# A change to a kernel

A Trainium2 kernel in raw Bass. Each change is traced through the code before it is run; then its result is given, and at the end why.

## The inputs

From the reference program:

~~~python
kernel_name = 'mk_gnn_preln_d1_gnn_r32_0dda8d'
_drawn_inputs = setup_inputs
def setup_inputs(seed: int=0):
    np.random.seed(seed)
    _w = jnp.asarray
    def _rec_inputs():
        import jax
        import jax.numpy as jnp
        _gk = jax.random.key(seed)
        x = -0.0001006 + 1 * jax.random.normal(jax.random.fold_in(_gk, 1), (3125, 96), jnp.float32)
        _s = jax.random.randint(jax.random.fold_in(_gk, 2), (50000,), 0, 3125, jnp.int32)
        _d = jax.random.randint(jax.random.fold_in(_gk, 3), (50000,), 0, 3125, jnp.int32)
        _loop = jnp.arange(3125, dtype=jnp.int32)
        src = jnp.concatenate([_s, _d, _loop])
        dst = jnp.concatenate([_d, _s, _loop])
        _o = jnp.argsort(dst, stable=True)
        src = src[_o]
        dst = dst[_o]
        edge_attr_17 = jax.random.uniform(jax.random.fold_in(_gk, 11), (103125, 17), jnp.float32, 0.0, 1)
        return (x, src, dst, edge_attr_17)
    x, src, dst, edge_attr_17 = _rec_inputs()
    def _L0_gnn_setup():
        import jax, jax.numpy as jnp
        import numpy as np
        N = 50000
        E = 25000
        D = 96
        ED = 17
        key = jax.random.key(seed)
        ks = jax.random.split(key, 12)
        x = jax.random.normal(ks[0], (N, D), dtype=jnp.float32)
        edge_index = jax.random.randint(ks[1], (2, E), 0, N, dtype=jnp.int64)
        edge_attr = jax.random.uniform(ks[2], (E, ED), dtype=jnp.float32)
        s = 1.0 / np.sqrt(ED)
        W1 = jax.random.uniform(ks[3], (D, ED), jnp.float32, -s, s)
        b1 = jax.random.uniform(ks[4], (D,), jnp.float32, -s, s)
        s = 1.0 / np.sqrt(D)
        W2 = jax.random.uniform(ks[5], (D, D), jnp.float32, -s, s)
        b2 = jax.random.uniform(ks[6], (D,), jnp.float32, -s, s)
        Ws = jax.random.uniform(ks[7], (D, D), jnp.float32, -s, s)
        bs = jax.random.uniform(ks[8], (D,), jnp.float32, -s, s)
        Wn = jax.random.uniform(ks[9], (D, D), jnp.float32, -s, s)
        bn = jax.random.uniform(ks[10], (D,), jnp.float32, -s, s)
        return {'x': x, 'edge_index': edge_index, 'edge_attr': edge_attr, 'W1': W1, 'b1': b1, 'W2': W2, 'b2': b2, 'Ws': Ws, 'bs': bs, 'Wn': Wn, 'bn': bn}
    _L0_gnn_all = _L0_gnn_setup()
    _L0_gnn_in = {k: v for k, v in _L0_gnn_all.items() if k in ('W1', 'b1', 'W2', 'b2', 'Ws', 'bs', 'Wn', 'bn')}
    del _L0_gnn_all
    return {'x': x, 'src': src, 'dst': dst, 'edge_attr_17': edge_attr_17, 'L0_gnn_W1': _L0_gnn_in['W1'], 'L0_gnn_b1': _L0_gnn_in['b1'], 'L0_gnn_W2': _L0_gnn_in['W2'], 'L0_gnn_b2': _L0_gnn_in['b2'], 'L0_gnn_Ws': _L0_gnn_in['Ws'], 'L0_gnn_bs': _L0_gnn_in['bs'], 'L0_gnn_Wn': _L0_gnn_in['Wn'], 'L0_gnn_bn': _L0_gnn_in['bn']}
def setup_inputs(seed=0):
    import zlib
    import numpy as np
    out = dict(_drawn_inputs(seed))
    spreads = {}
    factors = {}
    for name, (base, spread) in spreads.items():
        noise = np.random.default_rng([zlib.crc32(name.encode()), seed]).standard_normal(out[name].shape)
        drawn = base * np.exp(spread * noise) if base else spread * noise
        out[name] = jnp.asarray(drawn.astype(out[name].dtype))
    for name, factor in factors.items():
        out[name] = (out[name] * factor).astype(out[name].dtype)
    return out
~~~

## The kernel

This version passes the check below. Parts that the changes do not touch are left out, as marked.

~~~python
import concourse.bass as bass
from concourse import mybir
from contextlib import ExitStack
N, D, ED, E = 3125, 96, 17, 103125
P = 128
TILE = P
BLOCK = 4
HALF = 4
HTILES = BLOCK * HALF
UNIT = 2 * HALF
TILES = -(-E // TILE)
BLOCKS = -(-TILES // BLOCK)
UNITS = BLOCKS // UNIT
REST = BLOCKS - UNITS * UNIT
HALVES = -(-BLOCKS // HALF)
TPAD = HALVES * HTILES
PADS = TPAD * TILE - E
BPAD = HALVES * HALF
PEG = (3, 3)
BANKS = 3
SLOTS = 2 * BLOCK
UPEG = sum(PEG)
PMAX = max(PEG)
WIN = 32
SWEEP = 512
SWEEPS = -(-N // SWEEP)
AGGW = SWEEPS * SWEEP
NP = 125
NC = N // NP
OWN_S, CHUNK_S, FINAL_S, STORE_S = 2, 4, 6, 7
LIMS = -(-(BLOCKS + UNIT) // UNIT)
CHUNKS = [(0, 9), (9, 17), (17, NC)]
SHARES = [(5, 3, 1), (3, 4, 1), (4, 3, 1)]
assert [sum(n) for n in SHARES] == [c1 - c0 for c0, c1 in CHUNKS]
NPARTS = 3
A_PART = [0, 0, 0, 1, 1, 1, 2]
W_PART = [0, 1, 2, 0, 1, 2, 0]
KA = len(A_PART) * ED
KS = KA + NPARTS
KP = P
assert AGGW >= N + WIN and KS <= P and 0 < REST <= HALF and TILES - UNITS * UNIT * BLOCK <= HTILES - PMAX
PICKS = PMAX * TILE
PICKS_LATE = 3
def peg_before(u, k):
    return UPEG * u + (0 if k else -PEG[0])
def peg_slices(k):
    work = [(j, c) for j in range(PEG[k]) for c in range(NC)]
    return [work[q * len(work) // HALF:(q + 1) * len(work) // HALF] for q in range(HALF)]
def peg_slot(k, q, slot):
    part = peg_slices(k)[q]
    return part[slot * len(part) // SLOTS:(slot + 1) * len(part) // SLOTS]
def peg_ends(k, q):
    return [j for j, c in peg_slices(k)[q] if c == NC - 1]
def peg_bank(k, j):
    return (j + k * PEG[0]) % BANKS
def peg_reuse(k, j):
    order = [peg_bank(a, b) for a in range(2) for b in range(PEG[a])] * 2
    at = UPEG + j + k * PEG[0]
    return next(d for d in range(1, at) if order[at - d] == order[at])
def gnn_layer(nc, x, src, src_rows, dst, attr, attr_rows, w1, w1_part, b1, w2, ws, wn, out):
    fp32, bf16, fp16, i32 = (mybir.dt.float32, mybir.dt.bfloat16, mybir.dt.float16, mybir.dt.int32)
    ALU = mybir.AluOpType
    ACT = mybir.ActivationFunctionType
    AX = mybir.AxisListType
    x_v = x.rearrange("(p c) f -> p c f", p=NP)
    x_rows = x.rearrange("(c p) f -> p c f", p=NP)
    h_dram = nc.dram_tensor("h_rows", [N, D], fp32, kind="Internal").ap()
    h_v = h_dram.rearrange("(p c) f -> p c f", p=NP)
    with ExitStack() as ctx:
        def sb(name, shape, dt=fp32):
            return ctx.enter_context(nc.sbuf_tensor(name, shape, dt))
        def sem(name):
            return ctx.enter_context(nc.semaphore(name))
        def bank(name, dt=fp32):
            return ctx.enter_context(nc.psum_tensor(name, [P, 2048 // mybir.dt.size(dt)], dt))
# ... lines 76 to 113 left out
        first = sb("first", [P, 1])
# ... lines 115 to 119 left out
        srcx = [sb(f"srcx{k}", [NP, PICKS], fp16) for k in range(2)]
        pick = [sb(f"pick{k}", [NP, NC, PICKS], bf16) for k in range(2)]
        nat = [sb(f"nat{k}", [P, HTILES, ED]) for k in range(2)]
        nat_r = sb("nat_r", [P, HTILES, ED])
        stack = [sb(f"stack{k}", [P, HTILES, KP], bf16) for k in range(2)]
        stackT = [sb(f"stackT{k}", [KP, HTILES, TILE], bf16) for k in range(2)]
        g_sb = [sb(f"gathered{k}", [P, HTILES, D]) for k in range(2)]
        r_sb = [sb(f"relu{k}", [D + 1, BLOCK * TILE]) for k in range(2)]
        msg = [sb(f"msg{k}", [P, BLOCK, D]) for k in range(2)]
        hot = [sb(f"hot{k}", [P, BLOCK, WIN]) for k in range(2)]
        idx_one = sb("idx_one", [P, 1], i32)
        dst_one = sb("dst_one", [P, 1])
        nat_one = sb("nat_one", [P, ED])
# ... lines 133 to 139 left out
        w_in, dst_in, h_out = (sem(n) for n in ("w_in", "dst_in", "h_out"))
# ... lines 141 to 152 left out
        idx_in = [sem(f"idx_in{k}") for k in range(2)]
        srcb_in = [sem(f"srcb_in{k}") for k in range(2)]
        nat_in = [sem(f"nat_in{k}") for k in range(2)]
        stackT_in = [sem(f"stackT_in{k}") for k in range(2)]
        srcx_done, pick_done, ahi_done, ar_done, amid_done, stack_done = (
            sem(n) for n in ("srcx_done", "pick_done", "ahi_done", "ar_done", "amid_done", "stack_done"))
        gathered = [sem(f"gathered_in{s}") for s in range(UNIT)]
        l1_done, relu_done, l2_done, msg_done = (
            sem(n) for n in ("l1_done", "relu_done", "l2_done", "msg_done"))
        hot_done, scat_done, agg_done = (sem(n) for n in ("hot_done", "scat_done", "agg_done"))
        peg_done, evac_done = sem("peg_done"), sem("evac_done")
        row_io, early_done, early_sum = (sem(n) for n in ("row_io", "early_done", "early_sum"))
        own_done, chunk_done, fin_ps, fin_done = (sem(n) for n in ("own_done", "chunk_done", "fin_ps", "fin_done"))
        m_chunk, m_fin, m_out = (sem("m_" + n) for n in ("chunk", "fin", "out"))
# ... lines 167 to 169 left out
        block = ctx.enter_context(nc.Block())
        def known(i):
            return isinstance(i, int)
        def wait_count(eng, s, count):
            if not (known(count) and count < 1):
                eng.wait_ge(s, count)
        def landed(u, s):
            if known(u) and u < 0:
                return 0
            k, q = s // HALF, s % HALF
            each = max(0, min(BLOCK, HTILES - PEG[k] - q * BLOCK))
            first = BLOCK if k == 0 else each
            if known(u) and u == UNITS:
                each_last = max(0, min(BLOCK, TILES - (UNITS * UNIT + s) * BLOCK))
                return 16 * (first + each * (UNITS - 1) + each_last)
            return 16 * first + 16 * each * u
        def flag_on(eng):
            eng.wait_ge(flag_ready, 1)
            return eng.value_load(misfits[0:1, 0:1], min_val=0, max_val=TPAD * TILE)
        NODE_TASKS = -(-NC // 4)
        assert NODE_TASKS <= 2 * HALF
        ps_count = ps_g[peg_bank(1, 2)][0:1, 0:1]
        ps_fin = ps_l2[(FINAL_S - 1) % 2][0:NP, BLOCK * D:(BLOCK + 1) * D]
# ... lines 193 to 196 left out
        def _(sp):
            for q, (c0, c1) in enumerate(CHUNKS):
                sp.dma_start(x_sb[0:112, c0:c1], x_v[0:112, c0:c1]).then_inc(x_in[q], 16)
                sp.dma_start(x_sb[112:NP, c0:c1], x_v[112:NP, c0:c1]).then_inc(x_in[q], 16)
            def load_attr(u, k):
                h = 2 * u + k
                wait_count(sp, ar_done, h - 1)
                sp.dma_start(nat[k][:, :, :], attr[h]).then_inc(nat_in[k], 16)
            def load_half(u, k):
                h = 2 * u + k
                load_attr(u, k)
                wait_count(sp, srcx_done, h - 1)
                if not (known(u) and h == 0):
                    last_tiles = src_rows[bass.ds(h * HTILES + HTILES - PMAX, PMAX), :]
                    sp.dma_start(srcb[k][:, :], last_tiles.rearrange("t e -> (t e)").unsqueeze(0)
                                 .broadcast_to([NP, PICKS])).then_inc(srcb_in[k], 16)
                for q in range(HALF):
                    wait_count(sp, gathered[HALF * k + q], landed(u - 1, HALF * k + q))
                    sp.nop(nofuse=True)
                sp.dma_start(idx_sb[k][:, :], src[h]).then_inc(idx_in[k], 16)
            def transpose(u, k):
                h = 2 * u + k
                sp.wait_ge(stack_done, h + 1)
                sp.nop(nofuse=True)
                wait_count(sp, l1_done, HALF * (h - 1))
                sp.nop(nofuse=True)
                sp.dma_start_transpose(stackT[k][:, :, :], stack[k][:, :, :].rearrange("p t f -> p (t f)")
                                       ).then_inc(stackT_in[k], 16)
            sp.dma_start(dst_sb[:, :], dst).then_inc(dst_in, 16)
            load_half(0, 0)
            for t, w in ((w1_sb, w1), (w1_pick, w1_part), (b1_sb, b1), (w2_sb, w2), (ws_sb, ws), (wn_sb, wn)):
                sp.dma_start(t[:, :], w).then_inc(w_in, 16)
            load_half(0, 1)
            for q, (c0, c1) in enumerate(CHUNKS):
                for part in (h_dve, h_act, h_pool):
                    sp.wait_ge(part, q + 1)
                sp.dma_start(h_v[0:112, c0:c1], h_sb[0:112, c0:c1]).then_inc(h_out, 16)
                sp.dma_start(h_v[112:NP, c0:c1], h_sb[112:NP, c0:c1]).then_inc(h_out, 16)
            sp.dma_start(x_sb[0:112, :], x_rows[0:112, :]).then_inc(row_io, 16)
            sp.dma_start(x_sb[112:NP, :], x_rows[112:NP, :]).then_inc(row_io, 16)
            transpose(0, 0)
            for k in range(2):
                transpose(k, 1 - k)
                load_half(1, k)
            with sp.Fori(1, UNITS - 1) as u:
                transpose(u, 1)
                load_half(u + 1, 0)
                transpose(u + 1, 0)
                load_half(u + 1, 1)
            transpose(UNITS - 1, 1)
            load_half(UNITS, 0)
            load_attr(UNITS, 1)
            transpose(UNITS, 0)
            flag = flag_on(sp)
            sp.wait_ge(fin_done, NC)
            sp.dma_start(out[(NC - 1) * NP:NC * NP, :], fin_sb[:, :]).then_inc(row_io, 16)
            sp.wait_ge(row_io, 32 + 16 * NC)
            with sp.If(flag > 0):
                def load_tile(t):
                    wait_count(sp, m_gather, 16 * t)
                    sp.dma_start(idx_one[:, :], src_rows[bass.ds(t, 1), :].rearrange("t p -> p t")
                                 ).then_inc(m_idx, 16)
                    wait_count(sp, m_t, t)
                    sp.dma_start(nat_one[:, :], attr_rows[bass.ds(t * TILE, TILE), :]).then_inc(m_nat, 16)
                load_tile(0)
                with sp.Fori(1, TILES) as t:
                    load_tile(t)
                with sp.Fori(0, NC) as c:
                    sp.wait_ge(m_out, c + 1)
                    sp.dma_start(out[bass.ds(c * NP, NP), :], fin_sb[:, :]).then_inc(row_io, 16)
                sp.wait_ge(row_io, 32 + 32 * NC)
        @block.gpsimd
        def _(pool):
            pool.memset(ones[:, :], 1.0).then_inc(ones_set, 1)
            pool.iota(diff[:, :], [[1, P]], base=0, channel_multiplier=-1).then_inc(iota_set, 1)
            pool.iota(first_i[:, :], [[1, 1]], base=0, channel_multiplier=NC).then_inc(iota_set, 1)
            pool.iota(iota_i[:, :], [[1, SWEEP]], base=0, channel_multiplier=0).then_inc(iota_set, 1)
            pool.iota(lim_i[:, :], [[NP, LIMS], [0, UNIT]], base=-NP, channel_multiplier=0).then_inc(iota_set, 1)
            pool.memset(aggT[:, :], 0.0).then_inc(agg_zero, 1)
            def gather(u, k, tiles):
                pool.wait_ge(idx_in[k], 16 * u + 16)
                wait_count(pool, msg_done, HALF * (2 * u + k - 1))
                pool.nop(nofuse=True)
                for j in range(tiles):
                    pool.indirect_dma_start(
                        g_sb[k][:, j, :], None, h_dram[:, :],
                        bass.IndirectOffsetOnAxis(ap=idx_sb[k][:, j:j + 1], axis=0)
                    ).then_inc(gathered[HALF * k + j // BLOCK], 16)
            pool.wait_ge(scale_done, 1)
            for q, (c0, c1) in enumerate(CHUNKS):
                p0 = c1 - SHARES[q][2]
# ... lines 288 to 290 left out
                last.then_inc(p_step, 1)
                pool.wait_ge(p_step, q + 1)
                nc.gpsimd.tensor_scalar(h_sb[:, p0:c1, :], tmp_n[:, p0:c1, :], 0.0, None,
                                        ALU.max).then_inc(h_pool, 1)
            pool.wait_ge(h_out, 32 * len(CHUNKS))
            gather(0, 0, HTILES)
            gather(0, 1, HTILES - PEG[1])
            with pool.Fori(1, UNITS) as u:
                gather(u, 0, HTILES - PEG[0])
                gather(u, 1, HTILES - PEG[1])
            gather(UNITS, 0, TILES - UNITS * UNIT * BLOCK)
            with pool.If(flag_on(pool) > 0):
                pool.wait_ge(msg_done, BLOCKS)
                def gather_tile(t):
                    wait_count(pool, m_msg, t)
                    pool.wait_ge(m_idx, 16 * t + 16)
                    pool.nop(nofuse=True)
                    pool.indirect_dma_start(
                        g_sb[0][:, 0, :], None, h_dram[:, :],
                        bass.IndirectOffsetOnAxis(ap=idx_one[:, :], axis=0)).then_inc(m_gather, 16)
                gather_tile(0)
                with pool.Fori(1, TILES) as t:
                    gather_tile(t)
        @block.scalar
        def _(act):
            a = nc.scalar
            act.wait_ge(eps_set, 1)
            a.activation(eps[:, 1:2], eps[:, 0:1], ACT.Sqrt)
            act.wait_ge(var_done, 1)
            a.activation(stat[:, 5, :], stat[:, 4, :], ACT.Sqrt, bias=eps[0:NP, 0:1],
                         scale=1.0 / D).then_inc(std_done, 1)
            act.wait_ge(shift_done, 1)
            for (c0, c1), (dve_cols, act_cols, _) in zip(CHUNKS, SHARES):
                for c in range(c0 + dve_cols, c0 + dve_cols + act_cols):
                    last = a.activation(h_sb[:, c, :], x_sb[:, c, :], ACT.Relu, bias=stat[:, 0, c:c + 1],
                                        scale=stat[:, 3, c:c + 1])
                last.then_inc(h_act, 1)
            act.wait_ge(w_in, 96)
            a.copy(w1_hi[:, :], w1_sb[:, :]).then_inc(whi_done, 1)
            act.wait_ge(wr_done, 1)
            a.copy(w1_mid[:, :], w1_r[:, :]).then_inc(wmid_done, 1)
            def attr_hi(u, k):
                act.wait_ge(nat_in[k], 16 * u + 16)
                wait_count(act, stackT_in[k], 16 * u)
                a.copy(stack[k][:, :, 0:3 * ED].rearrange("p t (n f) -> p t n f", n=3),
                       nat[k][:, :, :].unsqueeze(2).broadcast_to([P, HTILES, 3, ED])).then_inc(ahi_done, 1)
            def attr_mid(u, k):
                act.wait_ge(ar_done, 2 * u + k + 1)
                a.copy(stack[k][:, :, 3 * ED:6 * ED].rearrange("p t (n f) -> p t n f", n=3),
                       nat_r[:, :, :].unsqueeze(2).broadcast_to([P, HTILES, 3, ED])).then_inc(amid_done, 1)
            def relu(u, s):
                b = UNIT * u + s
                act.wait_ge(l1_done, b + 1)
                wait_count(act, l2_done, b - 1)
                a.activation(r_sb[s % 2][0:D, :], ps_l1[s % 2][0:D, :], ACT.Relu).then_inc(relu_done, 1)
            def own_copy(c):
                act.wait_ge(l2_done, UNIT * c + FINAL_S)
                a.copy(own_chunk[:, :], hT[:, bass.ds(c * NP, NP)]).then_inc(own_done, 1)
            def store(c):
                act.wait_ge(fin_done, c + 1)
                act.dma_start(out[bass.ds(c * NP, NP), :], fin_sb[:, :]).then_inc(row_io, 16)
            def node_evacuate(i):
                act.wait_ge(node_ps, i + 1)
                n = min(4, NC - 4 * i)
                a.copy(hT_v[:, 4 * i:4 * i + n, :],
                       ps_g[i % 2][0:D, 0:n * NP].rearrange("p (c n) -> p c n", c=n)).then_inc(node_sb, 1)
            def turn(u, s, last=False):
                k, q = s // HALF, s % HALF
                early = known(u) and u == 0 and s < HALF
                if early:
                    node_evacuate(2 * s)
                relu(u, s)
                if q == 2 and not last:
                    attr_hi(u + 1, k)
                if q == 3 and not last:
                    attr_mid(u + 1, k)
                if early and 2 * s + 1 < NODE_TASKS:
                    node_evacuate(2 * s + 1)
                if s == OWN_S and not (known(u) and u == 0):
                    own_copy(u - 1)
                if s == STORE_S and not (known(u) and u == 0):
                    store(u - 1)
            for k in range(2):
                attr_hi(0, k)
                attr_mid(0, k)
            for s in range(UNIT):
                if s == 1:
                    act.wait_ge(h_dve, len(CHUNKS))
                    act.wait_ge(h_pool, len(CHUNKS))
                    a.copy(h_part[:, :, 0], h_sb[:, :, :]).then_inc(hhi_done, 1)
                if s == 3:
                    act.wait_ge(hr_done, 1)
                    a.copy(h_part[:, :, 1], tmp_n[:, :, :]).then_inc(hmid_done, 1)
                turn(0, s)
            act.wait_ge(node_sb, NODE_TASKS)
            act.wait_ge(own_rows, 1)
            with act.Fori(1, UNITS) as u:
                for s in range(UNIT):
                    turn(u, s)
            for s in range(REST):
                turn(UNITS, s, last=True)
            own_copy(NC - 1)
            with act.If(flag_on(act) > 0):
                def tile_step(t):
                    act.wait_ge(m_t, t + 1)
                    wait_count(act, m_l1, t)
                    a.copy(natT_one[:, :], one_t).then_inc(m_copy, 1)
                    act.wait_ge(m_l1, t + 1)
                    wait_count(act, m_l2, t)
                    a.activation(r_sb[0][0:D, 0:TILE], one_l1, ACT.Relu,
                                 bias=b1_sb[:, 0:1]).then_inc(m_relu, 1)
# ... lines 402 to 405 left out
        def _(pe):
            mm = nc.tensor.matmul
            pe.wait_ge(ones_set, 1)
            pe.wait_ge(dstf_ready, 1)
            mm(ps_l2[0][:, 0:BPAD], ones[0:1, :], dstf[0:1, 0:TPAD:BLOCK], start=True, stop=True).then_inc(base_ps, 1)
            pe.wait_ge(const_rows, 4)
            pe.wait_ge(idents, 1)
# ... lines 413 to 415 left out
            def node_task(i):
                wait_count(pe, node_sb, i - 1)
                for c in range(min(4, NC - 4 * i)):
                    last = nc.tensor.transpose(ps_g[i % 2][0:D, c * NP:(c + 1) * NP], h_sb[:, 4 * i + c, :],
                                               ident[0:NP, 0:NP])
                last.then_inc(node_ps, 1)
            def final(c):
                pe.wait_ge(own_done, c + 1)
                mm(ps_fin, own_chunk[:, :], ws_sb[:, :], start=True, stop=False)
                pe.wait_ge(chunk_done, c + 1)
                mm(ps_fin, agg_chunk[:, :], wn_sb[:, :], start=False, stop=True).then_inc(fin_ps, 1)
            def layer1(u, s):
                b = UNIT * u + s
                k, q = s // HALF, s % HALF
                if q == 0:
                    pe.wait_ge(stackT_in[k], 16 * u + 16)
                wait_count(pe, relu_done, b - 1)
                mm(ps_l1[s % 2][0:D, :], w1_s[:, :],
                   stackT[k][0:KS, q * BLOCK:(q + 1) * BLOCK, :].rearrange("k t e -> k (t e)"),
                   start=True, stop=True).then_inc(l1_done, 1)
            def layer2(u, s, j):
                b = UNIT * u + s
                if j == 0:
                    pe.wait_ge(relu_done, b + 1)
                    wait_count(pe, msg_done, b - 1)
                    if s == FINAL_S - 1 and not (known(u) and u == 0):
                        final(u - 1)
                last = mm(ps_l2[s % 2][:, j * D:(j + 1) * D], r_sb[s % 2][:, j * TILE:(j + 1) * TILE],
                          w2_sb[:, :], start=True, stop=True)
                if j == BLOCK - 1:
                    last.then_inc(l2_done, 1)
            def scatter(u, s, j):
                b = UNIT * u + s
                if j == 0:
                    pe.wait_ge(msg_done, b + 1)
                    pe.wait_ge(hot_done, b + 1)
                    wait_count(pe, agg_done, b)
                last = mm(ps_ag[0:D, 0:WIN], msg[s % 2][:, j, :], hot[s % 2][:, j, :],
                          start=(j == 0), stop=(j == BLOCK - 1))
                if j == BLOCK - 1:
                    last.then_inc(scat_done, 1)
            def gather(u, s, slot):
                k, q = s // HALF, s % HALF
                if q == 0 and slot == 0:
                    pe.wait_ge(pick_done, 2 * u + k + 1)
                for j, c in peg_slot(k, q, slot):
                    ps = ps_g[peg_bank(k, j)]
                    if c == 0:
                        wait_count(pe, evac_done, peg_before(u, k) + j - peg_reuse(k, j) + 1)
                    at = PMAX - PEG[k] + j
                    last = mm(ps[:, 0:NPARTS * D], pick[k][:, c, at * TILE:(at + 1) * TILE],
                              h_part[:, c].rearrange("p n f -> p (n f)"), start=(c == 0), stop=(c == NC - 1))
                    if c == NC - 1:
                        last.then_inc(peg_done, 1)
            def turn(u, s, last=False):
                early = known(u) and u == 0 and s < HALF
                if early:
                    node_task(2 * s)
                layer1(u, s)
                for j in range(BLOCK):
                    if not (known(u) and UNIT * u + s < 1):
                        layer2(*((u, s - 1) if s >= 1 else (u - 1, s + UNIT - 1)), j)
                    if not (early or last):
                        gather(u, s, j)
                for j in range(BLOCK):
                    if not (known(u) and UNIT * u + s < 2):
                        scatter(*((u, s - 2) if s >= 2 else (u - 1, s + UNIT - 2)), j)
                    if not (early or last):
                        gather(u, s, BLOCK + j)
                if early and 2 * s + 1 < NODE_TASKS:
                    node_task(2 * s + 1)
# ... lines 487 to 537 left out
        def _(dve):
            v = nc.vector
            steps = [0]
            def step(ins):
                steps[0] += 1
                ins.then_inc(v_step, 1)
                dve.wait_ge(v_step, steps[0])
# ... lines 545 to 567 left out
            for (c0, _), (dve_cols, _, _) in zip(CHUNKS, SHARES):
# ... lines 569 to 572 left out
                step(last)
                v.tensor_scalar(h_sb[:, c0:c1, :], tmp_n[:, c0:c1, :], 0.0, None, ALU.max).then_inc(h_dve, 1)
            dve.wait_ge(iota_set, 4)
            v.tensor_scalar(ident[:, :], diff[:, :], 0.0, None, ALU.is_equal).then_inc(idents, 1)
            v.tensor_copy(first[:, :], first_i[:, :]).then_inc(srcx_done, 1)
            v.tensor_copy(iota_f[:, :], iota_i[:, :]).then_inc(pick_done, 1)
            v.tensor_copy(lim[:, :], lim_i[:, :]).then_inc(early_done, 1)
            dve.wait_ge(dst_in, 16)
            v.tensor_copy(dstf[:, :], dst_sb[:, :]).then_inc(dstf_ready, 1)
            dve.wait_ge(base_ps, 1)
            v.tensor_scalar(base_b[:, :], ps_l2[0][:, 0:BPAD], 0.0, None, ALU.max).then_inc(base_read, 1)
            dve.wait_ge(base_read, 1)
            step(v.tensor_copy(base_i[:, :], base_b[0:1, :]))
# ... lines 586 to 595 left out
            def attr_r(u, k):
                h = 2 * u + k
                dve.wait_ge(ahi_done, h + 1)
                wait_count(dve, amid_done, h)
                wait_count(dve, stack_done, h)
                v.tensor_tensor(nat_r[:, :, :], nat[k][:, :, :], stack[k][:, :, 0:ED],
                                ALU.subtract).then_inc(ar_done, 1)
            def attr_lo(u, k):
                h = 2 * u + k
                dve.wait_ge(amid_done, h + 1)
                v.tensor_tensor(stack[k][:, :, 6 * ED:7 * ED], nat_r[:, :, :], stack[k][:, :, 3 * ED:4 * ED],
                                ALU.subtract).then_inc(stack_done, 1)
            def src_offsets(u, k):
                h = 2 * u + k
                dve.wait_ge(srcb_in[k], 16 * (u + k))
                wait_count(dve, pick_done, h - 1)
                v.tensor_scalar(srcx[k][:, :], srcb[k][:, :], first[0:NP, 0:1], None,
                                ALU.subtract).then_inc(srcx_done, 1)
                dve.wait_ge(srcx_done, h + 1)
            def picks(u, k, q, part):
                h = 2 * u + k
                if q == 0 and part == 0:
                    wait_count(dve, peg_done, peg_before(u - 1, k) + PEG[k])
                cols = slice((PMAX - PEG[k]) * TILE, PICKS)
                c0, c1 = NC * q // HALF, NC * (q + 1) // HALF
                mid = c1 - PICKS_LATE
                for c in range(mid, c1) if part else range(c0, mid):
                    last = v.tensor_scalar(pick[k][:, c, cols], srcx[k][:, cols], float(c), None, ALU.is_equal)
                if q == HALF - 1 and part:
                    last.then_inc(pick_done, 1)
            def message(u, s):
                b, k, q = UNIT * u + s, s // HALF, s % HALF
                dve.wait_ge(l2_done, b + 1)
                dve.wait_ge(gathered[s], landed(u, s))
                if q == HALF - 1:
                    wait_count(dve, evac_done, peg_before(u, k) + PEG[k])
                wait_count(dve, scat_done, b - 1)
                if s == FINAL_S - 1 and not (known(u) and u == 0):
                    finish(u - 1)
                v.tensor_tensor(msg[s % 2][:, :, :],
                                ps_l2[s % 2][:, 0:BLOCK * D].rearrange("p (j f) -> p j f", j=BLOCK),
                                g_sb[k][:, q * BLOCK:(q + 1) * BLOCK, :], ALU.mult).then_inc(msg_done, 1)
            def evacuate(u, k, j):
                dve.wait_ge(peg_done, peg_before(u, k) + j + 1)
                wait_count(dve, msg_done, HALF * (2 * u + k))
                v.tensor_reduce(g_sb[k][:, HTILES - PEG[k] + j, :],
                                ps_g[peg_bank(k, j)][:, 0:NPARTS * D].rearrange("p (n f) -> p f n", n=NPARTS),
                                AX.X, ALU.add).then_inc(evac_done, 1)
            def one_hot(u, s):
                b = UNIT * u + s
                wait_count(dve, scat_done, b - 1)
                v.tensor_tensor(hot[s % 2][:, :, :],
                                local[:, bass.ds(b * BLOCK, BLOCK)].unsqueeze(2).broadcast_to([P, BLOCK, WIN]),
                                iota_f[:, 0:WIN].unsqueeze(1).broadcast_to([P, BLOCK, WIN]),
                                ALU.is_equal).then_inc(hot_done, 1)
            def window(u, s):
                return dve.value_load(base_i[0:1, bass.ds(UNIT * u + s, 1)], min_val=0, max_val=N - 1)
            def aggregate(u, s, at):
                b = UNIT * u + s
                dve.wait_ge(scat_done, b + 1)
                wait_count(dve, agg_done, b)
                win = aggT[:, bass.ds(at, WIN)]
                v.tensor_tensor(win, win, ps_ag[0:D, 0:WIN], ALU.add).then_inc(agg_done, 1)
            def turn(u, s, last=False):
                k, q = s // HALF, s % HALF
                nu, nk = (u, 1) if s < HALF else (u + 1, 0)
                pu, ps = (u, s - 1) if s else (u - 1, UNIT - 1)
                qu, qs = (u, s - 2) if s >= 2 else (u - 1, s + UNIT - 2)
                adds = not (known(u) and UNIT * u + s < 2)
                before = not (known(u) and UNIT * u + s == 0)
                more = not last and not (known(u) and u == UNITS)
                eu, ek, eq = (u, k, q - 1) if q else (u, 0, HALF - 1) if k else (u - 1, 1, HALF - 1)
                if q == 0:
                    for j in peg_ends(ek, eq) if not known(eu) or 0 < 2 * eu + ek else []:
                        evacuate(eu, ek, j)
                if before:
                    message(pu, ps)
                if q:
                    for j in peg_ends(ek, eq) if not (last or known(eu) and 2 * eu + ek == 0) else []:
                        evacuate(eu, ek, j)
                if q == 0 and more:
                    src_offsets(nu, nk)
                if q == 0 and more:
                    attr_lo(nu, nk)
                if q == 3 and more:
                    attr_r(u + 1, k)
                if before:
                    one_hot(pu, ps)
                if more:
                    picks(nu, nk, q, 0)
                if adds:
                    at = window(qu, qs)
                if more:
                    picks(nu, nk, q, 1)
                if s == CHUNK_S + 1 and not (known(u) and u == 0):
                    dve.wait_ge(chunk_done, u)
                if adds:
                    aggregate(qu, qs, at)
                if s == CHUNK_S and not (known(u) and u == 0):
                    chunk(u - 1)
            def chunk(c):
                dve.wait_ge(agg_done, UNIT * c + UNIT + CHUNK_S - 1)
                dve.wait_ge(l2_done, UNIT * c + FINAL_S)
                v.tensor_copy(agg_chunk[:, :], aggT[:, bass.ds(c * NP, NP)]).then_inc(chunk_done, 1)
            def finish(c):
                dve.wait_ge(fin_ps, c + 1)
                dve.wait_ge(row_io, 32 + 16 * c)
                v.scalar_tensor_tensor(fin_sb[:, :], ps_fin, 0.0, x_sb[:, bass.ds(c, 1), :].rearrange("p c f -> p (c f)"),
                                       ALU.max, ALU.add).then_inc(fin_done, 1)
            attr_r(0, 0)
            dve.wait_ge(wmid_done, 1)
# ... lines 707 to 714 left out
            for s in range(UNIT):
# ... lines 716 to 727 left out
                if s == 2:
                    dve.wait_ge(hhi_done, 1)
                    dve.wait_ge(h_act, len(CHUNKS))
                    dve.wait_ge(h_pool, len(CHUNKS))
                    v.tensor_tensor(tmp_n[:, :, :], h_sb[:, :, :], h_part[:, :, 0], ALU.subtract).then_inc(hr_done, 1)
                if s == 4:
                    dve.wait_ge(hmid_done, 1)
                    v.tensor_tensor(h_part[:, :, 2], tmp_n[:, :, :], h_part[:, :, 1], ALU.subtract).then_inc(h_parts, 1)
                turn(0, s)
            with dve.Fori(1, UNITS) as u:
                for s in range(UNIT):
                    turn(u, s)
            for s in range(REST):
                turn(UNITS, s, last=True)
            message(UNITS, REST - 1)
            one_hot(UNITS, REST - 1)
            for b in range(BLOCKS - 2, BLOCKS):
                aggregate(b // UNIT, b % UNIT, window(b // UNIT, b % UNIT))
            dve.wait_ge(agg_done, BLOCKS)
            dve.wait_ge(fin_ps, NC - 1)
# ... lines 748 to 750 left out
            with dve.If(flag > 0):
                dve.wait_ge(fin_done, NC)
                masks = [0]
                def mask(ins):
                    masks[0] += 1
                    ins.then_inc(m_mask, 1)
                    dve.wait_ge(m_mask, masks[0])
# ... lines 758 to 762 left out
                def tile_step(t):
                    v.tensor_copy(dst_one[:, :], dstf[:, bass.ds(t, 1)]).then_inc(m_dst, 1)
                    dve.wait_ge(m_l2, t + 1)
                    dve.wait_ge(m_gather, 16 * t + 16)
# ... lines 767 to 779 left out
                with dve.Fori(1, TILES) as t:
                    tile_step(t)
                dve.wait_ge(m_agg, SWEEPS * TILES)
                with dve.Fori(0, NC) as c:
                    v.tensor_copy(own_chunk[:, :], hT[:, bass.ds(c * NP, NP)]).then_inc(m_chunk, 1)
                    v.tensor_copy(agg_chunk[:, :], aggT[:, bass.ds(c * NP, NP)]).then_inc(m_chunk, 1)
                    dve.wait_ge(m_fin, c + 1)
                    dve.wait_ge(row_io, 32 + 16 * NC + 16 * c)
                    v.scalar_tensor_tensor(fin_sb[:, :], ps_fin, 0.0,
                                           x_sb[:, bass.ds(c, 1), :].rearrange("p c f -> p (c f)"),
                                           ALU.max, ALU.add).then_inc(m_out, 1)
def kernel(x, src, dst, edge_attr_17, L0_gnn_W1, L0_gnn_b1, L0_gnn_W2, L0_gnn_b2, L0_gnn_Ws, L0_gnn_bs,
           L0_gnn_Wn, L0_gnn_bn):
    import numpy as np
    import concourse.bacc as bacc
    from concourse.bass_utils import run_bass_kernel_spmd
    def padded(a, fill):
        a = np.asarray(a)
        return np.concatenate([a, np.full((PADS, *a.shape[1:]), fill, a.dtype)])
    def by_half(a, fill, more=0):
        a = padded(a, fill)
        a = np.concatenate([a, np.full((more * HTILES * TILE, *a.shape[1:]), fill, a.dtype)])
        return np.ascontiguousarray(a.reshape(HALVES + more, HTILES, TILE, *a.shape[1:]).swapaxes(1, 2))
    src_h, dst_h = by_half(src, 0), by_half(dst, -1)
    b1, b2, bs, bn = (np.asarray(b)[None, :] for b in (L0_gnn_b1, L0_gnn_b2, L0_gnn_bs, L0_gnn_bn))
    w1_t = np.asarray(L0_gnn_W1).T
    parts = np.concatenate([np.repeat(W_PART, ED), np.arange(NPARTS)])
    arrays = {
        "x_in": np.ascontiguousarray(x),
        "src_half": src_h,
        "src_rows": padded(src, 0).reshape(TPAD, TILE),
        "dst_tiles": np.ascontiguousarray(dst_h.swapaxes(0, 1).reshape(TILE, TPAD)),
        "attr_half": by_half(edge_attr_17, 0, 1),
        "attr_rows": padded(edge_attr_17, 0),
        "w1_rows": np.concatenate([w1_t] * len(W_PART) + [b1] * NPARTS),
        "w1_part": (parts[:, None] == np.arange(NPARTS)[None, :]).astype(np.float32),
        "b1_col": np.ascontiguousarray(b1.T),
# ... lines 817 to 821 left out
    args = [nc.dram_tensor(n, a.shape, mybir.dt.from_np(a.dtype), kind="ExternalInput").ap()
            for n, a in arrays.items()]
    out = nc.dram_tensor("out_rows", [N, D], mybir.dt.float32, kind="ExternalOutput").ap()
# ... lines 825 to 828 left out
~~~

## The check

Each version is built for the chip and then run in the instruction-level simulator with its race detector on. The run must end, and the outputs must be finite and agree with the reference within bounds. A version can fail by a data race, a semaphore race, a deadlock, NaN or inf, wrong values, a read of memory that it has not written, or a refusal by the build. The simulator fills memory that was never written with NaN and refuses most reads of bytes that still belong to an earlier tile. The race detector takes semaphore waits and drains, with what follows from them, as order. Queue order serves between TensorE's matmuls and transposes, except in the row-tile case below; on another engine it does not order a compute instruction's write after an earlier compute instruction's read, whatever the distance. It also counts as data races, when nothing orders them, two engines on one PSUM bank and 32-partition quadrant, reads included; two matmuls from different row tiles of one tiling mode into one bank and quadrant; and two Pool instructions in which different Q7 cores both read or both write the same 16 partitions, the cores being counted from each operand's start partition. A wait on an engine's compute instruction covers its earlier compute instructions. Most reads of SBUF or PSUM bytes last written under another tensor's name are refused, padding included.

## Change 1, to the kernel above

~~~diff
--- before.py
+++ after.py
@@ -41,6 +41,13 @@
 assert AGGW >= N + WIN and KS <= P and 0 < REST <= HALF and TILES - UNITS * UNIT * BLOCK <= HTILES - PMAX
 PICKS = PMAX * TILE
 PICKS_LATE = 3
+PAIR = 2
+ROW_SLOTS = [(0, 8), (8, 20), (20, 28), (28, 40), (40, 48), (48, 64), (64, 72)]
+ROW_TURNS = {2 + i: (72 + 4 * i, 76 + 4 * i) for i in range(PAIR * UNIT - 2)}
+ROW_J = HTILES - PMAX - 1
+ROW_LAST = TILES - 1 - UNITS * UNIT * BLOCK
+ROW_TILES = [(2 * u + 1) * HTILES + ROW_J for u in range(3, UNITS, PAIR)] + [TILES - 1]
+assert UNITS % PAIR == 1 and max(b for _, b in ROW_TURNS.values()) == TILE and HTILES - PMAX - ROW_J == 1
 def peg_before(u, k):
     return UPEG * u + (0 if k else -PEG[0])
 def peg_slices(k):
@@ -57,7 +64,7 @@
     order = [peg_bank(a, b) for a in range(2) for b in range(PEG[a])] * 2
     at = UPEG + j + k * PEG[0]
     return next(d for d in range(1, at) if order[at - d] == order[at])
-def gnn_layer(nc, x, src, src_rows, dst, attr, attr_rows, w1, w1_part, b1, w2, ws, wn, out):
+def gnn_layer(nc, x, src, src_rows, row_src, dst, attr, attr_rows, w1, w1_part, b1, w2, ws, wn, out):
     fp32, bf16, fp16, i32 = (mybir.dt.float32, mybir.dt.bfloat16, mybir.dt.float16, mybir.dt.int32)
     ALU = mybir.AluOpType
     ACT = mybir.ActivationFunctionType
@@ -123,6 +130,8 @@
         nat_r = sb("nat_r", [P, HTILES, ED])
         stack = [sb(f"stack{k}", [P, HTILES, KP], bf16) for k in range(2)]
         stackT = [sb(f"stackT{k}", [KP, HTILES, TILE], bf16) for k in range(2)]
+        row_idx = sb("row_idx", [1, TILE], i32)
+        row_sb = sb("row_sb", [P, D])
         g_sb = [sb(f"gathered{k}", [P, HTILES, D]) for k in range(2)]
         r_sb = [sb(f"relu{k}", [D + 1, BLOCK * TILE]) for k in range(2)]
         msg = [sb(f"msg{k}", [P, BLOCK, D]) for k in range(2)]
@@ -157,6 +166,7 @@
         srcx_done, pick_done, ahi_done, ar_done, amid_done, stack_done = (
             sem(n) for n in ("srcx_done", "pick_done", "ahi_done", "ar_done", "amid_done", "stack_done"))
         gathered = [sem(f"gathered_in{s}") for s in range(UNIT)]
+        row_idx_in, rows_in, row_copied = sem("row_idx_in"), sem("rows_in"), sem("row_copied")
         l1_done, relu_done, l2_done, msg_done = (
             sem(n) for n in ("l1_done", "relu_done", "l2_done", "msg_done"))
         hot_done, scat_done, agg_done = (sem(n) for n in ("hot_done", "scat_done", "agg_done"))
@@ -180,9 +190,31 @@
             each = max(0, min(BLOCK, HTILES - PEG[k] - q * BLOCK))
             first = BLOCK if k == 0 else each
             if known(u) and u == UNITS:
-                each_last = max(0, min(BLOCK, TILES - (UNITS * UNIT + s) * BLOCK))
+                each_last = max(0, min(BLOCK, TILES - 1 - (UNITS * UNIT + s) * BLOCK))
                 return 16 * (first + each * (UNITS - 1) + each_last)
             return 16 * first + 16 * each * u
+        def unit_of(at):
+            return PAIR * at[0] + 1 + at[1]
+        def last_slot(eng, at):
+            v, a = at
+            if a == 0 and not known(v):
+                eng.wait_ge(row_copied, 16 * v)
+            else:
+                eng.wait_ge(gathered[UNIT - 1], 16 * v + 16 * (2 + a))
+        def rows_free(eng, v):
+            eng.wait_ge(row_idx_in, 16 * v + 16)
+            eng.nop(nofuse=True)
+            if known(v):
+                eng.wait_ge(h_out, 32 * len(CHUNKS))
+            else:
+                eng.wait_ge(row_copied, 16 * v)
+            eng.nop(nofuse=True)
+        def row_numbers(engine, part):
+            return nc.values_load_multi_w_load_instructions(
+                row_idx[0:1, part[0]:part[1]], engines=[engine], min_val=0, max_val=N - 1)[1]
+        def row_gathers(eng, part, rows):
+            for p, r in zip(range(*part), rows):
+                eng.dma_start(row_sb[p:p + 1, :], h_dram[bass.ds(r, 1), :]).then_inc(rows_in, 16)
         def flag_on(eng):
             eng.wait_ge(flag_ready, 1)
             return eng.value_load(misfits[0:1, 0:1], min_val=0, max_val=TPAD * TILE)
@@ -202,7 +234,7 @@
                 h = 2 * u + k
                 wait_count(sp, ar_done, h - 1)
                 sp.dma_start(nat[k][:, :, :], attr[h]).then_inc(nat_in[k], 16)
-            def load_half(u, k):
+            def load_half(u, k, at=None, parts=(None, None), first=None):
                 h = 2 * u + k
                 load_attr(u, k)
                 wait_count(sp, srcx_done, h - 1)
@@ -210,10 +242,26 @@
                     last_tiles = src_rows[bass.ds(h * HTILES + HTILES - PMAX, PMAX), :]
                     sp.dma_start(srcb[k][:, :], last_tiles.rearrange("t e -> (t e)").unsqueeze(0)
                                  .broadcast_to([NP, PICKS])).then_inc(srcb_in[k], 16)
+                if parts[0] is not None:
+                    row_gathers(sp, parts[0], row_numbers(mybir.EngineType.SP, parts[0]))
                 for q in range(HALF):
-                    wait_count(sp, gathered[HALF * k + q], landed(u - 1, HALF * k + q))
+                    if at is not None and HALF * k + q == UNIT - 1:
+                        last_slot(sp, at)
+                    else:
+                        wait_count(sp, gathered[HALF * k + q], landed(u - 1, HALF * k + q))
                     sp.nop(nofuse=True)
                 sp.dma_start(idx_sb[k][:, :], src[h]).then_inc(idx_in[k], 16)
+                if first is not None:
+                    rows_free(sp, first)
+                if parts[1] is not None:
+                    row_gathers(sp, parts[1], row_numbers(mybir.EngineType.SP, parts[1]))
+            def deliver(v, k, j):
+                u = PAIR * v + 1
+                sp.wait_ge(rows_in, 16 * TILE * v)
+                sp.nop(nofuse=True)
+                sp.wait_ge(msg_done, HALF * (2 * u + k - 1))
+                sp.nop(nofuse=True)
+                sp.dma_start(g_sb[k][:, j, :], row_sb[:, :]).then_inc(row_copied, 16)
             def transpose(u, k):
                 h = 2 * u + k
                 sp.wait_ge(stack_done, h + 1)
@@ -238,15 +286,25 @@
             for k in range(2):
                 transpose(k, 1 - k)
                 load_half(1, k)
-            with sp.Fori(1, UNITS - 1) as u:
+            def pair(v):
+                u = unit_of((v, 0))
                 transpose(u, 1)
-                load_half(u + 1, 0)
+                if not known(v):
+                    deliver(v, 1, ROW_J)
+                sp.dma_start(row_idx[:, :], row_src[:, bass.ds(TILE * v, TILE)]).then_inc(row_idx_in, 16)
+                load_half(u + 1, 0, (v, 0), (None, ROW_SLOTS[0]), first=v)
                 transpose(u + 1, 0)
-                load_half(u + 1, 1)
-            transpose(UNITS - 1, 1)
-            load_half(UNITS, 0)
-            load_attr(UNITS, 1)
-            transpose(UNITS, 0)
+                load_half(u + 1, 1, (v, 0), ROW_SLOTS[1:3])
+                transpose(u + 1, 1)
+                load_half(u + 2, 0, (v, 1), ROW_SLOTS[3:5])
+                transpose(u + 2, 0)
+                load_half(u + 2, 1, (v, 1), ROW_SLOTS[5:7])
+            pair(0)
+            with sp.Fori(1, UNITS // PAIR) as v:
+                pair(v)
+            deliver(UNITS // PAIR, 0, ROW_LAST)
+            sp.wait_ge(srcb_in[1], 16 * (UNITS + 1))
+            sp.wait_ge(idx_in[1], 16 * (UNITS + 1))
             flag = flag_on(sp)
             sp.wait_ge(fin_done, NC)
             sp.dma_start(out[(NC - 1) * NP:NC * NP, :], fin_sb[:, :]).then_inc(row_io, 16)
@@ -295,10 +353,15 @@
             pool.wait_ge(h_out, 32 * len(CHUNKS))
             gather(0, 0, HTILES)
             gather(0, 1, HTILES - PEG[1])
-            with pool.Fori(1, UNITS) as u:
+            with pool.Fori(1, 1 + PAIR) as u:
                 gather(u, 0, HTILES - PEG[0])
                 gather(u, 1, HTILES - PEG[1])
-            gather(UNITS, 0, TILES - UNITS * UNIT * BLOCK)
+            with pool.Fori(1 + PAIR, UNITS, PAIR) as u:
+                gather(u, 0, HTILES - PEG[0])
+                gather(u, 1, HTILES - PEG[1] - 1)
+                gather(u + 1, 0, HTILES - PEG[0])
+                gather(u + 1, 1, HTILES - PEG[1])
+            gather(UNITS, 0, TILES - UNITS * UNIT * BLOCK - 1)
             with pool.If(flag_on(pool) > 0):
                 pool.wait_ge(msg_done, BLOCKS)
                 def gather_tile(t):
@@ -354,9 +417,11 @@
                 n = min(4, NC - 4 * i)
                 a.copy(hT_v[:, 4 * i:4 * i + n, :],
                        ps_g[i % 2][0:D, 0:n * NP].rearrange("p (c n) -> p c n", c=n)).then_inc(node_sb, 1)
-            def turn(u, s, last=False):
+            def turn(u, s, last=False, part=None):
                 k, q = s // HALF, s % HALF
                 early = known(u) and u == 0 and s < HALF
+                if part is not None:
+                    rows = row_numbers(mybir.EngineType.Activation, part)
                 if early:
                     node_evacuate(2 * s)
                 relu(u, s)
@@ -370,6 +435,8 @@
                     own_copy(u - 1)
                 if s == STORE_S and not (known(u) and u == 0):
                     store(u - 1)
+                if part is not None:
+                    row_gathers(act, part, rows)
             for k in range(2):
                 attr_hi(0, k)
                 attr_mid(0, k)
@@ -384,9 +451,15 @@
                 turn(0, s)
             act.wait_ge(node_sb, NODE_TASKS)
             act.wait_ge(own_rows, 1)
-            with act.Fori(1, UNITS) as u:
-                for s in range(UNIT):
-                    turn(u, s)
+            def pair(v):
+                u = unit_of((v, 0))
+                for i in range(PAIR * UNIT):
+                    if i == min(ROW_TURNS):
+                        rows_free(act, v)
+                    turn(u + i // UNIT, i % UNIT, part=ROW_TURNS.get(i))
+            pair(0)
+            with act.Fori(1, UNITS // PAIR) as v:
+                pair(v)
             for s in range(REST):
                 turn(UNITS, s, last=True)
             own_copy(NC - 1)
@@ -623,10 +696,15 @@
                     last = v.tensor_scalar(pick[k][:, c, cols], srcx[k][:, cols], float(c), None, ALU.is_equal)
                 if q == HALF - 1 and part:
                     last.then_inc(pick_done, 1)
-            def message(u, s):
+            def message(u, s, at=None):
                 b, k, q = UNIT * u + s, s // HALF, s % HALF
                 dve.wait_ge(l2_done, b + 1)
-                dve.wait_ge(gathered[s], landed(u, s))
+                if at is not None and s == UNIT - 1:
+                    last_slot(dve, at)
+                else:
+                    dve.wait_ge(gathered[s], landed(u, s))
+                if known(u) and u == UNITS and s == ROW_LAST // BLOCK:
+                    dve.wait_ge(row_copied, 16 * len(ROW_TILES))
                 if q == HALF - 1:
                     wait_count(dve, evac_done, peg_before(u, k) + PEG[k])
                 wait_count(dve, scat_done, b - 1)
@@ -656,8 +734,12 @@
                 wait_count(dve, agg_done, b)
                 win = aggT[:, bass.ds(at, WIN)]
                 v.tensor_tensor(win, win, ps_ag[0:D, 0:WIN], ALU.add).then_inc(agg_done, 1)
-            def turn(u, s, last=False):
+            def turn(u, s, last=False, at=None):
                 k, q = s // HALF, s % HALF
+                if at is not None and s == 0:
+                    at = (at[0], 0) if at[1] else (at[0] - 1, 1)
+                if known(u) and u == 1:
+                    at = None
                 nu, nk = (u, 1) if s < HALF else (u + 1, 0)
                 pu, ps = (u, s - 1) if s else (u - 1, UNIT - 1)
                 qu, qs = (u, s - 2) if s >= 2 else (u - 1, s + UNIT - 2)
@@ -669,7 +751,7 @@
                     for j in peg_ends(ek, eq) if not known(eu) or 0 < 2 * eu + ek else []:
                         evacuate(eu, ek, j)
                 if before:
-                    message(pu, ps)
+                    message(pu, ps, at)
                 if q:
                     for j in peg_ends(ek, eq) if not (last or known(eu) and 2 * eu + ek == 0) else []:
                         evacuate(eu, ek, j)
@@ -734,11 +816,15 @@
                     dve.wait_ge(hmid_done, 1)
                     v.tensor_tensor(h_part[:, :, 2], tmp_n[:, :, :], h_part[:, :, 1], ALU.subtract).then_inc(h_parts, 1)
                 turn(0, s)
-            with dve.Fori(1, UNITS) as u:
-                for s in range(UNIT):
-                    turn(u, s)
+            def pair(n):
+                for a in range(PAIR):
+                    for s in range(UNIT):
+                        turn(unit_of((n, a)), s, at=(n, a))
+            pair(0)
+            with dve.Fori(1, UNITS // PAIR) as n:
+                pair(n)
             for s in range(REST):
-                turn(UNITS, s, last=True)
+                turn(UNITS, s, last=True, at=(UNITS // PAIR, 0))
             message(UNITS, REST - 1)
             one_hot(UNITS, REST - 1)
             for b in range(BLOCKS - 2, BLOCKS):
@@ -800,14 +886,15 @@
         a = padded(a, fill)
         a = np.concatenate([a, np.full((more * HTILES * TILE, *a.shape[1:]), fill, a.dtype)])
         return np.ascontiguousarray(a.reshape(HALVES + more, HTILES, TILE, *a.shape[1:]).swapaxes(1, 2))
-    src_h, dst_h = by_half(src, 0), by_half(dst, -1)
+    src_rows, dst_h = padded(src, 0).reshape(TPAD, TILE), by_half(dst, -1)
     b1, b2, bs, bn = (np.asarray(b)[None, :] for b in (L0_gnn_b1, L0_gnn_b2, L0_gnn_bs, L0_gnn_bn))
     w1_t = np.asarray(L0_gnn_W1).T
     parts = np.concatenate([np.repeat(W_PART, ED), np.arange(NPARTS)])
     arrays = {
         "x_in": np.ascontiguousarray(x),
-        "src_half": src_h,
-        "src_rows": padded(src, 0).reshape(TPAD, TILE),
+        "src_half": by_half(src, 0, 1),
+        "src_rows": np.concatenate([src_rows, np.zeros((HTILES, TILE), src_rows.dtype)]),
+        "row_src": src_rows[ROW_TILES].reshape(1, -1),
         "dst_tiles": np.ascontiguousarray(dst_h.swapaxes(0, 1).reshape(TILE, TPAD)),
         "attr_half": by_half(edge_attr_17, 0, 1),
         "attr_rows": padded(edge_attr_17, 0),
~~~

### Trace

1. The hunks in order.
 - Constants: `PAIR`, `ROW_SLOTS`, `ROW_TURNS`, `ROW_J`, `ROW_LAST`, `ROW_TILES`.
 - `gnn_layer` takes `row_src`.
 - New SBUF: `row_idx` [1,128] i32 and `row_sb` [128,96] fp32.
 - New semaphores: `row_idx_in`, `rows_in`, `row_copied`.
 - `landed` counts one tile fewer in the last unit.
 - Helpers: `unit_of`, `last_slot`, `rows_free`, `row_numbers`, `row_gathers`.
 - SP: `load_half` gains row DMAs and another slot-7 wait; `deliver` and `pair` are new; a full `load_half(UNITS, 1)` replaces `load_attr(UNITS, 1)`.
 - Pool: tile 12 of half 1 is dropped in odd units from 3, and the last tile of unit 25.
 - Act: row DMAs inside turns, loop by pairs.
 - DVE: `message` takes `at`, loop by pairs.
 - Host: `src_half` and `src_rows` get one more half; `row_src` is new.

2. Constants. TILES = 806, BLOCKS = 202, UNITS = 25, REST = 2, HALVES = 51, TPAD = 816. ROW_J = 12, ROW_LAST = 805-800 = 5. ROW_TILES has u = 3,5,...,23 (11 tiles) plus tile 805, so 12, and UNITS // PAIR = 12. ROW_TURNS covers i = 2..15 with parts 72..128; ROW_SLOTS covers 0..72. Together the 128 rows are each written once. The assertion holds: 25 % 2 = 1, the maximum is 128, and 16-3-12 = 1.

3. Which rows go where? `pair(0)` loads `row_src` tile 0, which is half 7 tile 12 (u = 3). `pair(1)` runs `deliver(1, 1, 12)` with u = 3, matching it. `pair(11)` delivers entry 10 (u = 23) and then loads entry 11, tile 805. `deliver(12, 0, 5)` puts that in half 50, position 5: 50*16+5 = 805. The destinations match.

4. Pool omissions. `Fori(1, 3)` is full for u = 1, 2. `Fori(3, 25, 2)` gives u = 3,...,23, 12 tiles in the odd unit's half 1 and 13 in the even one's. The last call issues 805-800 = 5 tiles. Exactly the delivered tiles are missing.

5. Does `gathered[7]` still count right? It takes one gather per unit, for u = 0, 1, 2 and even u from 4. After (v=0,a=0), u = 1: 32, and `16*v+16*(2+a)` is 32. After u = 2: 48, wait 48. After u = 4 (v=1,a=1): 64, wait 16+48. After u = 24 (v=11,a=1): 14 gathers, 224; wait 176+48 = 224. For symbolic v with a = 0 the wait is `row_copied` at 16v, which is the v-th delivery. Counts agree.

6. DVE's `at`. In `turn(unit (n,1), 0)` it becomes (n,0), and `message` is of that unit's slot 7. In `turn(unit (n,0), 0)` it becomes (n-1,1). For n = 1 this is unit 2, wait 48. For u = 1 it is `None`, so `landed(0, 7)` = 16. The tail's `at=(12,0)` at s = 0 becomes (11,1), wait 224. Message (25,1) waits `row_copied` 16*12 = 192: 11 loop deliveries plus the final one. `landed(25, 1)` has each_last = 805-804 = 1, Pool's tile 4. Closed.

7. Is the delivery ordered against `g_sb` readers and writers? `deliver` waits `msg_done` at 4*(2u+k-1). For u = 3, k = 1 this is 24: all of units 0..2, including the last reader of `g_sb[1][:,12]`. For (25,0) it is 196, units 0..23 plus slots 0..3 of unit 24. The next Pool write of that column, gather(4,1), waits `msg_done` 32, after message (3,7), which waited for `row_copied`. `evacuate` writes columns 13..15 only.

8. `row_sb` reuse. The copy reads after `rows_in` >= 2048v. New row writes on SP and on Act both follow `rows_free`, whose symbolic branch waits `row_copied` 16v. On v = 0 both wait `h_out` 96, so `h_dram` is written before it is read. The Trainium skill's DMA page says that only the full completion count orders DMAs; every wait here is a full total. All 128 partitions are written by row DMAs before the copy.

9. Can `rows_in` be met early by another round? Two queues increment it, but round v's DMAs start only after `row_copied` 16v, which follows the wait for 2048v. Only the complete set reaches the value. The maximum is 24576. `row_idx_in` and `row_copied` advance once a pair behind the same chain.

10. `row_idx` overwrite. SP's DMA in `pair(v)` comes after `deliver`'s wait for all rows of v-1. Each row DMA is issued after the register loads that supply its address, on SP and on Act, so the last reads precede those completions. `pair(0)` writes it before either reader, which waits `row_idx_in` 16.

11. Deadlock? Act stops at turn (u,2), u = 2v+1, for `row_idx_in` and `row_copied`. SP needs `transpose(u, 1)`, whose `stack_done` comes from DVE turn (u,0) and whose `l1_done` is 8u. It then needs the rows of Act's turns through (2v,7), plus `msg_done` 8u from DVE turn (u,0). None waits for Act's turn (u,2). Act's row DMAs in turn (2v,7) follow `attr_mid` and `store`, which depend on DVE, PE and attribute loads that SP issued earlier. DVE's message (u,7) at turn (u+1,0) needs the delivery, and SP reaches it before `load_half(u+1, 0)`. No cycle.

12. Last loads. `pair(11)` gives transposes (23,1),(24,0),(24,1),(25,0), as in the previous tail. `load_half(25, 1)` has h = 51. `src[51]` lies in 52 halves; `src_rows` 829..831 lie in 832; the attribute array has 52. Its `srcx_done` wait is 50; the initial copy gives 1 and h = 49 gives 50, so `srcb[1]` has been read. `attr_hi(25, 1)` runs in Act turn (24,6), after `transpose(25, 0)`'s needs are met by DVE turn (24,4), the steady order. `srcb_in[1]` and `idx_in[1]` end at 16*26, the counts that SP waits for.

13. `idx_sb[1]` in odd units from 3: 12 gathers are covered by slots 4, 5, 6 through `landed`; slot 7 uses no index column. Its overwrite is safe.

14. Unrolling unit 1 makes u an integer. `eu, ek` = (0,1) at s = 0 gives 0 < 1, so evacuations still run; the `u == 0` guards do not fire.

15. Operands. Single-partition DMAs, a DRAM row at a register offset, and an SBUF-to-SBUF copy by SP are within what DMA reaches; no PSUM is involved. At most 16 row numbers are loaded at once on SP. New SBUF is under 1 KiB. The argument order in `arrays` matches the signature in the printed part; the `kernel` tail is partly left out, as is part of `tile_step`, which this change does not alter.

16. Weighing. No fault followed from the printed lines. The riskiest new access is `row_sb` and `row_idx` reuse by SP and Act; `deliver`'s `rows_in` wait and `rows_free`'s `row_copied` wait close it. What remains open is the register loader's behaviour. The forecast is that the version passes.

Verdict before the run: it passes the check (chance of passing: 80 in 100).

### Result

The version passed the check.

## Why change 1 passed

A near version failed with a semaphore race:

~~~text
SemaphoreRace: The program ends on core 0 but no engine of the core is ordered after these semaphore increments. Wait for each on core 0 before the program ends (a plain Pool drain also waits for Pool's own DMAs):
  semaphore $142 srcb_in1: SP (I-2100) (incremented it to 416)
~~~

From that version to this one:

~~~diff
--- before.py
+++ after.py
@@ -304,4 +304,6 @@
                 pair(v)
             deliver(UNITS // PAIR, 0, ROW_LAST)
+            sp.wait_ge(srcb_in[1], 16 * (UNITS + 1))
+            sp.wait_ge(idx_in[1], 16 * (UNITS + 1))
             flag = flag_on(sp)
             sp.wait_ge(fin_done, NC)
~~~

Easiest to break was the end of the program. `load_half(u + 2, 1, (v, 1), ROW_SLOTS[5:7])` in `pair(11)` is a full load for unit 25, half 1, where the earlier tail issued only `load_attr(UNITS, 1)`. Counting it, `srcb_in[1]` is incremented for h = 1, 3, ..., 51: 26 loads, so 416.

The only other printed wait on it, `dve.wait_ge(srcb_in[k], 16 * (u + k))`, reaches 16 * 25 = 400 at u = 24, k = 1. Nothing consumes the last load.

The near version lacks the two new SP waits, and its message names exactly this: `srcb_in1`, "incremented it to 416", and "no engine of the core is ordered after these semaphore increments". `sp.wait_ge(srcb_in[1], 16 * (UNITS + 1))` waits for 416 and supplies the order.

The second line does the same for `idx_in[1]`. Its last printed Pool wait is also 400, in `gather(24, 1)`, while SP raises it to 416. The message does not list it, so no run shows that line alone to be needed.

The rule that some engine must be ordered after such a DMA increment before the program ends comes from the message. The earlier kernel was safe here because it never issued those two loads; its last attribute load was waited for by `attr_hi(25, 1)`.

On a chip. No chip run of this version is shown, and a pass in the simulator leaves that open.

The trace in hindsight. The forecast was right. Step 12 came nearest: it gives both end counts, 16*26, as what SP waits for, but never asks whether anything else waits that high, so the end-of-program rule is not stated. Step 16 then names `row_sb` and `row_idx` reuse as the riskiest access, whereas the near run broke on `srcb_in[1]`. The pass settles, for the simulator, the doubt left open about the register loader, and the ordering of row DMAs from two queues. Step 15 could check the argument order only in the printed part of `kernel`.

To carry over. When a loop is regrouped so that its last trip issues loads that no instruction consumes, compare the final increment of each such load's semaphore with the largest wait on it, since the checker requires some engine to be ordered after each such load's increment before the program ends.
